# Prologue rebalanced across engines (layer-norm apply, key copies, zeroing of counts, split load of x) and message evacuation moved inside the source-row routine

A Trainium2 kernel in raw Bass, reviewed for correctness before it was run.

## The reference

~~~python
import numpy as np
import jax
import jax.numpy as jnp
def _softmax(x, axis=-1):
    return jax.nn.softmax(x, axis=axis)
def _gelu(x):
    return jax.nn.gelu(x, approximate=True)
def _silu(x):
    return jax.nn.silu(x)
def _sigmoid(x):
    return jax.nn.sigmoid(x)
def _layernorm(x, axis=-1, eps=1e-05):
    m = jnp.mean(x, axis=axis, keepdims=True)
    v = jnp.var(x, axis=axis, keepdims=True)
    return (x - m) / jnp.sqrt(v + eps)
def _scatter_add(tgt, idx, src, axis=0):
    return tgt.at[idx].add(src)
def _segment_sum(src, seg, n):
    return jax.ops.segment_sum(src, seg, n)
kernel_name = 'mk_gnn_preln_d1_gnn_r8_b7c4c7'
def setup_inputs(seed: int=0):
    np.random.seed(seed)
    _w = jnp.asarray
    def _rec_inputs():
        import jax
        import jax.numpy as jnp
        _gk = jax.random.key(seed)
        x = -0.0001126 + 1 * jax.random.normal(jax.random.fold_in(_gk, 1), (1250, 768), jnp.float32)
        src = jax.random.randint(jax.random.fold_in(_gk, 2), (40000,), 0, 1250, jnp.int32)
        dst = jax.random.randint(jax.random.fold_in(_gk, 3), (40000,), 0, 1250, jnp.int32)
        _o = jnp.argsort(dst, stable=True)
        src = src[_o]
        dst = dst[_o]
        edge_type_3 = jax.random.randint(jax.random.fold_in(_gk, 12), (40000,), 0, 3, jnp.int32)
        node_type_3 = jax.random.randint(jax.random.fold_in(_gk, 13), (1250,), 0, 3, jnp.int32)
        return (x, src, dst, edge_type_3, node_type_3)
    x, src, dst, edge_type_3, node_type_3 = _rec_inputs()
    def _L0_gnn_setup():
        import jax, jax.numpy as jnp
        import numpy as np
        NUM_NODES = 1250
        NUM_EDGES = 20000
        IN_CH = 768
        TYPE_DIM = 128
        HID = 768
        OUT = 768
        NUM_REL = 3
        NUM_NODE_TYPE = 3
        def _glorot(key, shape):
            fan_in, fan_out = (shape[-2], shape[-1])
            lim = (6.0 / (fan_in + fan_out)) ** 0.5
            return jax.random.uniform(key, shape, jnp.float32, -lim, lim)
        def rgcn_conv(h, src, dst, edge_type, w_rel, w_root, bias):
            num_nodes = h.shape[0]
            xw = jnp.einsum('nd,rde->rne', h, w_rel)
            msg = xw[edge_type, src]
            onehot = jax.nn.one_hot(edge_type, NUM_REL, dtype=h.dtype)
            count = jax.ops.segment_sum(onehot, dst, num_segments=num_nodes)
            inv = jnp.where(count > 0, 1.0 / jnp.maximum(count, 1.0), 0.0)
            msg = msg * inv[dst, edge_type][:, None]
            agg = jax.ops.segment_sum(msg, dst, num_segments=num_nodes)
            return agg + h @ w_root + bias
        key = jax.random.key(seed)
        ks = jax.random.split(key, 16)
        d1 = IN_CH + TYPE_DIM
        inp = {'x': jax.random.normal(ks[0], (NUM_NODES, IN_CH), jnp.float32), 'node_type': jax.random.randint(ks[1], (NUM_NODES,), 0, NUM_NODE_TYPE, jnp.int32), 'edge_index': jax.random.randint(ks[2], (2, NUM_EDGES), 0, NUM_NODES, jnp.int32), 'edge_type': jax.random.randint(ks[3], (NUM_EDGES,), 0, NUM_REL, jnp.int32), 'node_emb': jax.random.normal(ks[4], (NUM_NODE_TYPE, TYPE_DIM), jnp.float32), 'w_rel1': _glorot(ks[5], (NUM_REL, d1, d1)), 'w_root1': _glorot(ks[6], (d1, d1)), 'b1': jnp.zeros((d1,), jnp.float32), 'w_rel2': _glorot(ks[7], (NUM_REL, d1, HID)), 'w_root2': _glorot(ks[8], (d1, HID)), 'b2': jnp.zeros((HID,), jnp.float32), 'w_rel3': _glorot(ks[9], (NUM_REL, HID, OUT)), 'w_root3': _glorot(ks[10], (HID, OUT)), 'b3': jnp.zeros((OUT,), jnp.float32)}
        return inp
    _L0_gnn_all = _L0_gnn_setup()
    _L0_gnn_in = {k: v for k, v in _L0_gnn_all.items() if k in ('node_emb', 'w_rel1', 'w_root1', 'b1', 'w_rel2', 'w_root2', 'b2', 'w_rel3', 'w_root3', 'b3')}
    del _L0_gnn_all
    return {'x': x, 'src': src, 'dst': dst, 'edge_type_3': edge_type_3, 'node_type_3': node_type_3, 'L0_gnn_node_emb': _L0_gnn_in['node_emb'], 'L0_gnn_w_rel1': _L0_gnn_in['w_rel1'], 'L0_gnn_w_root1': _L0_gnn_in['w_root1'], 'L0_gnn_b1': _L0_gnn_in['b1'], 'L0_gnn_w_rel2': _L0_gnn_in['w_rel2'], 'L0_gnn_w_root2': _L0_gnn_in['w_root2'], 'L0_gnn_b2': _L0_gnn_in['b2'], 'L0_gnn_w_rel3': _L0_gnn_in['w_rel3'], 'L0_gnn_w_root3': _L0_gnn_in['w_root3'], 'L0_gnn_b3': _L0_gnn_in['b3']}
def reference(x, src, dst, edge_type_3, node_type_3, L0_gnn_node_emb, L0_gnn_w_rel1, L0_gnn_w_root1, L0_gnn_b1, L0_gnn_w_rel2, L0_gnn_w_root2, L0_gnn_b2, L0_gnn_w_rel3, L0_gnn_w_root3, L0_gnn_b3):
    import jax
    import jax.numpy as jnp
    def _L0_gnn_ref(x, node_type, edge_index, edge_type, node_emb, w_rel1, w_root1, b1, w_rel2, w_root2, b2, w_rel3, w_root3, b3):
        import jax, jax.numpy as jnp
        import numpy as np
        NUM_NODES = 1250
        NUM_EDGES = 20000
        IN_CH = 768
        TYPE_DIM = 128
        HID = 768
        OUT = 768
        NUM_REL = 3
        NUM_NODE_TYPE = 3
        def _glorot(key, shape):
            fan_in, fan_out = (shape[-2], shape[-1])
            lim = (6.0 / (fan_in + fan_out)) ** 0.5
            return jax.random.uniform(key, shape, jnp.float32, -lim, lim)
        def rgcn_conv(h, src, dst, edge_type, w_rel, w_root, bias):
            num_nodes = h.shape[0]
            xw = jnp.einsum('nd,rde->rne', h, w_rel)
            msg = xw[edge_type, src]
            onehot = jax.nn.one_hot(edge_type, NUM_REL, dtype=h.dtype)
            count = jax.ops.segment_sum(onehot, dst, num_segments=num_nodes)
            inv = jnp.where(count > 0, 1.0 / jnp.maximum(count, 1.0), 0.0)
            msg = msg * inv[dst, edge_type][:, None]
            agg = jax.ops.segment_sum(msg, dst, num_segments=num_nodes)
            return agg + h @ w_root + bias
        src, dst = (edge_index[0], edge_index[1])
        h = jnp.concatenate([x, node_emb[node_type]], axis=-1)
        h = jax.nn.relu(rgcn_conv(h, src, dst, edge_type, w_rel1, w_root1, b1))
        h = jax.nn.relu(rgcn_conv(h, src, dst, edge_type, w_rel2, w_root2, b2))
        h = jax.nn.relu(rgcn_conv(h, src, dst, edge_type, w_rel3, w_root3, b3))
        return h
    edge_index = jnp.stack([src, dst])
    h = jnp.maximum(_layernorm(x, axis=-1), 0.0)
    x = x + _L0_gnn_ref(h, node_type_3, edge_index, edge_type_3, L0_gnn_node_emb, L0_gnn_w_rel1, L0_gnn_w_root1, L0_gnn_b1, L0_gnn_w_rel2, L0_gnn_w_root2, L0_gnn_b2, L0_gnn_w_rel3, L0_gnn_w_root3, L0_gnn_b3)
    return x
_drawn_inputs = setup_inputs
def setup_inputs(seed=0):
    import zlib
    import numpy as np
    out = dict(_drawn_inputs(seed))
    spreads = {'L0_gnn_b1': (0.0, 0.1), 'L0_gnn_b2': (0.0, 0.1), 'L0_gnn_b3': (0.0, 0.1)}
    factors = {}
    for name, (base, spread) in spreads.items():
        noise = np.random.default_rng([zlib.crc32(name.encode()), seed]).standard_normal(out[name].shape)
        drawn = base * np.exp(spread * noise) if base else spread * noise
        out[name] = jnp.asarray(drawn.astype(out[name].dtype))
    for name, factor in factors.items():
        out[name] = (out[name] * factor).astype(out[name].dtype)
    return out
~~~

## The kernel before

This version passed the check below.

Parts that the change does not touch are left out, as marked.

~~~python
from contextlib import ExitStack
import concourse.bass as bass
from concourse import mybir
P = 128
N = 1250
NODE_TILES = (N + P - 1) // P
FULL_ROWS = (NODE_TILES - 1) * P
LAST_ROWS = N - FULL_ROWS
IN_CH = 768
TYPE_DIM = 128
RELS = 3
MATS = RELS + 1
EDGES = 40000
K_TILES = (7, 7, 6)
T = (7, 6, 6)
LAYERS = 3
FIRST = (0, T[0], T[0] + T[1])
BLOCKS = sum(T)
CHUNKS = ((0, 417), (417, 417), (834, 416))
CHUNK = 417
BANK = 512
H0_CHUNKS = tuple((c, min(BANK, N - c)) for c in range(0, N, BANK))
SUB = 125
SUBS = 2
GROUPS = EDGES // (SUB * SUBS)
HALVES = 2
GP = GROUPS // HALVES
HE = EDGES // GP
WIN = 12
WIN_COLS = NODE_TILES * RELS * WIN
N_PAD = 1264
LAST_WIN = N_PAD - WIN
RING = 4
FAR_STEPS = 7
SCANS0 = K_TILES[0]
EARLY = 2
ROUNDS = GROUPS // RING
ROUNDS_FIRST = 3
ROUNDS_SPLIT = 2
EARLY_ROUNDS = NODE_TILES + K_TILES[0] + ROUNDS_SPLIT
TINY = 1e-30
EXPONENT = 0x7F800000
INVERSE_BITS = float(254 << 23)
TOP = 2.0 ** 14
K_BOUND = 1024.0
LN_BOUND = 27.8
EPS = 1e-5
# ... lines 48 to 50 left out
ALU = mybir.AluOpType
ACT = mybir.ActivationFunctionType
AX = mybir.AxisListType
RMAX = bass.bass_isa.ReduceOp.max
RING_CREDIT = RING
BANK_CREDIT = 2
SLOT_CREDIT = 4
STORE_CREDIT = 64
RESID_CREDIT = 32
DONE_CREDIT = 1
SRC_CREDIT = 1
SRC_B_CREDIT = 1
SCAN_INC = 2 * 16
OWN_INC = MATS * 16
OWN0 = 2
IN0 = 2 * OWN_INC
LAST = LAYERS - 1
START = (EARLY, 0, 1)
ROOT_SET = 1
# ... lines 70 to 80 left out
class Steps:
    def __init__(self, eng, semaphore):
        self.eng, self.semaphore, self.base, self.count = eng, semaphore, 0, 0
    def then(self, instruction):
        self.count += 1
        instruction.then_inc(self.semaphore, 1)
        self.eng.wait_ge(self.semaphore, self.base + self.count)
def gnn_kernel(nc, x, src, dst, edge_type, node_type, node_emb,
               w_rel1, w_root1, b1, w_rel2, w_root2, b2, w_rel3, w_root3, b3, out):
# ... lines 90 to 92 left out
    with ExitStack() as ctx:
        def sb(name, shape, dt):
            return ctx.enter_context(nc.sbuf_tensor(name, shape, dt))
        def sem(name):
            return ctx.enter_context(nc.semaphore(name))
# ... lines 98 to 161 left out
        row_i = flat_i[0:1, used:used + GROUPS].bitcast(I32)
        used += GROUPS
        most_i = flat_i[0:1, used:used + 1].bitcast(I32)
        far = flat_i[0:SUB, used + 2:used + 10]
        ring_keys = flat_i[0:SUB, used + 10:used + 10 + RING]
        gate = flat_i[0:SUB, used + 14:used + 15 + RING]
        shifts = flat_i[0:SUB, used + 20:used + 21]
        assert used + 21 <= RELS * N
        src_squares = part[0:SUB, 0:RING * P // 2].bitcast(F16).rearrange("p (s c) -> p s c", s=RING)
        resid = flat_b[:, 0:2 * NODE_TILES * P].rearrange("p (s j c) -> p s j c", s=2, j=NODE_TILES)
        pair = ctx.enter_context(nc.psum_tensor("pair", [P, 2, BANK], F32))
        trio = ctx.enter_context(nc.psum_tensor("trio", [P, 2, 3, BANK], F32))
        edges_in, x_in, small_in = sem("edges_in"), sem("x_in"), sem("small_in")
        consts_made, counts_zeroed = sem("consts_made"), sem("counts_zeroed")
        keys_made, keys_turned, keys_kept = sem("keys_made"), sem("keys_turned"), sem("keys_kept")
        rows_made, rows_kept = sem("rows_made"), sem("rows_kept")
        main_hot, src_hot, ring_keyed = sem("main_hot"), sem("src_hot"), sem("ring_keyed")
        src_squared, src_hot_b = sem("src_squared"), sem("src_hot_b")
        group_counted, group_added = sem("group_counted"), sem("group_added")
        far_hot, far_counted, far_added = sem("far_hot"), sem("far_counted"), sem("far_added")
        counts_done = sem("counts_done")
        degrees_ready, degrees_taken, inverted = sem("degrees_ready"), sem("degrees_taken"), sem("inverted")
        var_ready, std_ready, x_normed = sem("var_ready"), sem("std_ready"), sem("x_normed")
        h0_ready, h0_hi, h0_lo = sem("h0_ready"), sem("h0_hi"), sem("h0_lo")
        scan_in, scan_used = (sem("scan_in_a"), sem("scan_in_b")), sem("scan_used")
        w_in, w_hi, w_used = sem("w_in"), sem("w_hi"), sem("w_used")
        max_local, max_over_all, scales_ready = sem("max_local"), sem("max_over_all"), sem("scales_ready")
        msg_ready, msg_hi, msg_split = sem("msg_ready"), sem("msg_hi"), sem("msg_split")
        root_ready, root_taken = sem("root_ready"), sem("root_taken")
        rel_ready, rel_taken, rel_added = sem("rel_ready"), sem("rel_taken"), sem("rel_added")
        h_scaled, h_hi, block_done = sem("h_scaled"), sem("h_hi"), sem("block_done")
        resid_in, out_turned, out_added, stored = sem("resid_in"), sem("out_turned"), sem("out_added"), sem("stored")
        bias_turned = sem("bias_turned")
        dve_step, far_step = sem("dve_step"), sem("far_step")
        def own_view(l, half):
            ks = 4 if half == 0 else K_TILES[l] - 4
            return ks, w_raw[:, 0:ks * MATS * P]
        block = ctx.enter_context(nc.Block())
        @block.sync
        def _(sp):
            for a, arr in enumerate((dst, src, edge_type)):
                sp.dma_start(ed[:, a], arr.rearrange("(h p i) -> p h i", h=HALVES, p=GP)
                             ).then_inc(edges_in, 16)
            for r in range(RELS):
                sp.dma_start(type_i[r:r + 1, :], node_type.rearrange("(a n) -> a n", a=1)
                             ).then_inc(small_in, 16)
            sp.dma_start(emb, node_emb).then_inc(small_in, 16)
            for l in range(LAYERS):
                sp.dma_start(bias_rows[FIRST[l]:FIRST[l] + T[l], :],
                             bias[l].rearrange("(t p) -> t p", p=P)).then_inc(small_in, 16)
            sp.dma_start(x_sb[:, 0:NODE_TILES - 1, :],
                         x[0:FULL_ROWS, :].rearrange("(j p) c -> p j c", p=P)).then_inc(x_in, 16)
            sp.dma_start(x_sb[0:LAST_ROWS, NODE_TILES - 1, :], x[FULL_ROWS:N, :]).then_inc(x_in, 16)
            def load_scan(l, kt, half):
                cols = T[l] * P
                for q in range(2):
                    sp.dma_start(w_raw[:, q * cols:(q + 1) * cols],
                                 mats[l][2 * half + q][bass.ds(kt * P, P), :]).then_inc(w_in, 16)
            def load_own(l, t, half):
                ks, raw = own_view(l, half)
                view = raw.rearrange("p (k m e) -> p k m e", k=ks, m=MATS)
# ... lines 223 to 226 left out
            for n in range(SCANS0):
                if n >= 2:
                    sp.wait_ge(scan_used, n - 1)
                for m in range(MATS):
                    sp.dma_start(scan_bufs[n % 2][:, m * T[0] * P:(m + 1) * T[0] * P],
                                 mats[0][m][n * P:(n + 1) * P, :]).then_inc(scan_in[n % 2], 16)
            sp.wait_ge(rows_kept, 1)
            load_own(0, 0, 0)
            sp.wait_ge(w_used, 1)
            load_own(0, 0, 1)
            def block_loads(l, t, next_l, next_t):
                before = used_before(l, t)
                for half in range(scans(l)):
                    sp.wait_ge(w_used, before + half)
                    load_scan(l + 1, t, half)
                if l == LAST:
                    slot = sp.snap(t % 2)
                    sp.wait_ge(stored, 32 * t + STORE_CREDIT - 32)
                    sp.wait_ge(resid_in, 32 * t + RESID_CREDIT)
                    for j0, nj, rows in ((0, NODE_TILES - 1, P), (NODE_TILES - 1, 1, LAST_ROWS)):
                        sp.dma_start(
# ... lines 248 to 250 left out
                if next_l is not None:
                    for half in range(2):
                        sp.wait_ge(w_used, before + scans(l) + half)
                        load_own(next_l, next_t, half)
            for l in range(LAYERS):
                if l == LAST:
                    sp.wait_ge(root_ready, FIRST[LAST])
                with sp.Fori(0, T[l] - 1) as t:
                    block_loads(l, t, l, t + 1)
                block_loads(l, T[l] - 1, l + 1 if l < LAST else None, 0)
        @block.gpsimd
        def _(pool):
            pool.iota(iota_i, [[1, WIN_COLS]], base=0, channel_multiplier=0).then_inc(consts_made, 1)
            pool.iota(part_id_i, [[0, 1]], base=0, channel_multiplier=1).then_inc(consts_made, 1)
            pool.memset(ident[:], 1.0).then_inc(consts_made, 1)
            pool.wait_ge(consts_made, 3)
            pool.affine_select(out=ident[:], in_=ident[:], compare_op=ALU.is_equal, fill=0.0, base=0,
                               pattern=[[-1, P]], channel_multiplier=1).then_inc(consts_made, 1)
            pool.memset(ones_h[:], 1.0).then_inc(consts_made, 1)
            pool.memset(one[:], 1.0).then_inc(consts_made, 1)
            pool.memset(counts[:, NODE_TILES // 2:], 0.0).then_inc(counts_zeroed, 1)
            def join(n):
                pool.wait_ge(max_local, n)
                pool.partition_all_reduce(over_all[:], local[:], P, RMAX).then_inc(max_over_all, 1)
            join(1)
            join(2)
            pool.wait_ge(keys_kept, 2)
            with pool.Fori(0, GROUPS // RING) as it:
                pool.wait_ge(src_hot, it * RING + SRC_CREDIT)
                pool.tensor_copy(ring_keys, keys_t[:, 1, 0, bass.ds(it * RING, RING)]).then_inc(ring_keyed, 1)
                pool.wait_ge(ring_keyed, it + 1)
                pool.tensor_tensor(gate[:, RING:RING + 1], ident[0:SUB, 0:1], ident[0:SUB, 0:1], ALU.mult)
                for slot in range(RING):
                    g = it * RING + slot
                    pool.wait_ge(group_counted, g + RING_CREDIT - RING + 1)
                    pool.tensor_tensor(gate[:, slot:slot + 1], ident[0:SUB, 0:1], ident[0:SUB, 0:1], ALU.mult)
                    pool.tensor_scalar(ring_src[0:SUB, slot, 0, :], iota_h[0:SUB, 0:P],
                                       ring_keys[:, slot:slot + 1], None, ALU.is_equal).then_inc(src_hot, 1)
            for n in range(3, 7):
                join(n)
        @block.scalar
        def _(act):
            act.wait_ge(var_ready, 1)
            nc.scalar.activation(std, var_eps, ACT.Sqrt).then_inc(std_ready, 1)
            for k in range(K_TILES[0]):
                act.wait_ge(h0_ready, k + 1)
                for c, (c0, cw) in enumerate(H0_CHUNKS):
                    last = nc.scalar.activation(h_a[:, 0, k, c0:c0 + cw], trio[:, k % 2, c, 0:cw],
                                                ACT.Relu if k < IN_CH // P else ACT.Copy)
                last.then_inc(h0_hi, 1)
            def split_w(l, t, half, in_count):
                ks, raw = own_view(l, half)
                act.wait_ge(w_in, in_count)
                nc.scalar.activation(
                    w_split[:, 4 * half:4 * half + ks, 0].rearrange("p k m e -> p k (m e)"),
                    raw.rearrange("p (k e) -> p k e", k=ks), ACT.Copy, scale=sc[:, l, W_SCALE:W_SCALE + 1]
                ).then_inc(w_hi, 1)
            def source_rows(it):
                act.wait_ge(src_hot_b, it * RING + SRC_B_CREDIT)
                for slot in range(RING):
                    g = it * RING + slot
                    nc.scalar.activation(src_squares[:, slot, :], iota_h[0:SUB, 0:P], ACT.Square, scale=-1.0,
                                         bias=keys_t[:, 1, 1, bass.ds(g, 1)]).then_inc(src_squared, 1)
                for slot in range(RING):
                    g = it * RING + slot
                    act.wait_ge(src_squared, g + 1)
                    act.wait_ge(group_counted, g + RING_CREDIT - RING + 1)
                    nc.scalar.activation(ring_src[0:SUB, slot, 1, :], src_squares[:, slot, :], ACT.Relu, scale=-1.0,
                                         bias=one[0:SUB]).then_inc(src_hot_b, 1)
            act.wait_ge(scales_ready, w_scaled_at(0))
            split_w(0, 0, 0, OWN_INC)
            for n in range(ROUNDS_FIRST):
                source_rows(n)
            split_w(0, 0, 1, IN0)
            source_rows(ROUNDS_FIRST)
            def store(t):
                act.wait_ge(out_added, t + 1)
                act.wait_ge(stored, 32 * t + STORE_CREDIT)
                slot = act.snap(t % 2)
                for j0, nj, rows in ((0, NODE_TILES - 1, P), (NODE_TILES - 1, 1, LAST_ROWS)):
# ... lines 331 to 333 left out
                    ).then_inc(stored, 16)
            def high_message(l, g, j, bank, rows, msgs):
                act.wait_ge(msg_ready, NODE_TILES * g + j + 1)
                nc.scalar.activation(msgs[0][0:rows, bass.ds(j, 1), :].rearrange("p j e -> p (j e)"),
                                     pair[0:rows, bank, 0:RELS * P], ACT.Copy,
# ... lines 339 to 342 left out
            def take_root(l, g, to, from_set=ROOT_SET):
                act.wait_ge(root_ready, g + 1)
                for c, (c0, cw) in enumerate(CHUNKS):
                    last = nc.scalar.activation(to[:, c0:c0 + cw], trio[:, from_set, c, 0:cw], ACT.Identity,
# ... lines 347 to 349 left out
            def split_next(l, t, next_l, next_t):
                act.wait_ge(scales_ready, w_scaled_at(next_l))
                for half in range(2):
                    split_w(next_l, next_t, half, in_before(l, t) + scans(l) * SCAN_INC + (half + 1) * OWN_INC)
            def high_h(l, t, done):
                act.wait_ge(h_scaled, FIRST[l] + t + 1)
                nc.scalar.activation(h_in[l + 1][:, 0, bass.ds(t, 1), :].rearrange("p k n -> p (k n)"),
                                     done[:], ACT.Copy).then_inc(h_hi, 1)
            def act_block(l, t, next_l, next_t, stores):
                g = FIRST[l] + t
# ... lines 360 to 362 left out
                if l < LAST:
                    act.wait_ge(block_done, g + DONE_CREDIT)
                take_root(l, g, acc)
                if next_l is not None:
                    split_next(l, t, next_l, next_t)
                if l < LAST:
                    high_h(l, t, acc)
            for l in range(LAYERS):
                act.wait_ge(scales_ready, m_scaled_at(l))
                if l == 0:
                    for b in range(EARLY):
                        ahead = ROUNDS_FIRST + b * EARLY_ROUNDS + 1
                        with act.Fori(0, NODE_TILES // 2 - 1) as jj:
                            for bank in range(2):
                                source_rows(ahead + 2 * jj + bank)
                                high_message(0, b, 2 * jj + bank, bank, P, early_msgs[b])
                        for j in range(NODE_TILES - 2, NODE_TILES):
                            source_rows(ahead + j)
                            high_message(0, b, j, j % 2, P if j < NODE_TILES - 1 else LAST_ROWS, early_msgs[b])
                        ahead += NODE_TILES
                        with act.Fori(ahead, ahead + K_TILES[0]) as it:
                            source_rows(it)
                        ahead += K_TILES[0]
                        take_root(0, b, early_accs[b], 0)
                        if b:
                            high_h(0, b - 1, early_accs[b - 1])
                        for half in range(2):
                            split_w(0, b + 1, half, in_before(0, b) + scans(0) * SCAN_INC + (half + 1) * OWN_INC)
                            if b < EARLY - 1:
                                source_rows(ahead + half)
                    high_h(0, EARLY - 1, early_accs[EARLY - 1])
                if l == LAST:
                    act.wait_ge(block_done, FIRST[LAST] + DONE_CREDIT)
                    act_block(l, 0, l, 1, False)
                with act.Fori(START[l], T[l] - 1) as t:
                    act_block(l, t, l, t + 1, l == LAST)
                act_block(l, T[l] - 1, l + 1 if l < LAST else None, 0, l == LAST)
            store(T[LAST] - 1)
            act.wait_ge(stored, 32 * T[LAST] + STORE_CREDIT)
        @block.vector
        def _(dve):
            steps = Steps(dve, dve_step)
            then = steps.then
            V = nc.vector
            V.memset(counts[:, 0:NODE_TILES // 2], 0.0).then_inc(counts_zeroed, 1)
            dve.wait_ge(edges_in, 48)
            d_i = ed[:, 0]
            src_f = ed[:, 1].rearrange("p h i -> p (h i)")
            rel_f = ed[:, 2].rearrange("p h i -> p (h i)")
            flat = [keys[:, a].rearrange("p h u i -> p (h u i)") for a in range(4)]
            V.tensor_scalar(src_hi, src_f, 7, None, ALU.logical_shift_right)
            V.tensor_scalar(src_lo, src_f, P - 1, None, ALU.bitwise_and)
            V.tensor_reduce(highest, d_i, AX.X, ALU.max)
            then(V.tensor_reduce(lowest, d_i, AX.X, ALU.min))
# ... lines 417 to 429 left out
            V.tensor_scalar(flat[0], key_tmp, -1.0, None, ALU.add).then_inc(keys_made, 1)
            dve.wait_ge(small_in, 16 * (RELS + 1 + LAYERS))
            dve.wait_ge(consts_made, 6)
            dve.wait_ge(bias_turned, 1)
# ... lines 434 to 438 left out
            V.tensor_reduce(local[:, 1:2], bias_sb[:], AX.X, ALU.max,
                            apply_absolute_value=True).then_inc(max_local, 1)
            def c_(l, k):
                return sc[:, l, k:k + 1]
            def scale_of(l, bound, scale, back):
# ... lines 444 to 450 left out
            V.tensor_copy(bias_max[:], over_all[:, 1:2])
            then(V.tensor_scalar(c_(0, B1), over_all[:, 0:1], LN_BOUND, None, ALU.max))
            then(scale_of(0, B1, H_SCALE, H_BACK))
            then(V.tensor_tensor(c_(0, H_TOP), c_(0, B1), c_(0, H_SCALE), ALU.mult))
            V.tensor_copy(local[:, 0:1], c_(0, H_TOP)).then_inc(scales_ready, 1)
            V.tensor_scalar(hot_type, type_i, part_id[0:RELS], c_(0, H_SCALE)[0:RELS],
                            ALU.is_equal, ALU.mult).then_inc(x_normed, 1)
            def scan_first(n):
                dve.wait_ge(scan_in[n % 2], (n // 2 + 1) * MATS * 16)
                V.tensor_reduce(tile_max[:, n:n + 1], scan_bufs[n % 2], AX.X, ALU.max,
                                apply_absolute_value=True).then_inc(scan_used, 1)
            dve.wait_ge(x_in, 32)
            for j in range(NODE_TILES):
                rows = P if j < NODE_TILES - 1 else LAST_ROWS
                for s in range(2):
                    V.bn_stats(stats[0:rows, j, 6 * s:6 * s + 6], x_sb[0:rows, j, 384 * s:384 * s + 384])
            if LAST_ROWS < P:
                V.memset(mean_var[:, NODE_TILES - 1, :], 1.0)
            then(V.tensor_copy(local[:, 1:2], bias_max[:]))
            for j in range(NODE_TILES):
                rows = P if j < NODE_TILES - 1 else LAST_ROWS
                ins = V.bn_aggr(mean_var[0:rows, j, :], stats[0:rows, j, :])
            then(ins)
            V.tensor_scalar(var_eps, mean_var[:, :, 1], EPS, None, ALU.add).then_inc(var_ready, 1)
            dve.wait_ge(std_ready, 1)
            then(V.reciprocal(rstd, std))
            then(V.tensor_tensor(newton, rstd, rstd, ALU.mult))
            then(V.tensor_tensor(newton2, newton, var_eps, ALU.mult))
            then(V.tensor_scalar(newton, newton2, -0.5, 1.5, ALU.mult, ALU.add))
            then(V.tensor_tensor(newton2, newton, rstd, ALU.mult))
            then(V.tensor_scalar(rstd, newton2, c_(0, H_SCALE), None, ALU.mult))
            for j in range(NODE_TILES):
                rows = P if j < NODE_TILES - 1 else LAST_ROWS
                ins = V.tensor_scalar(x_sb[0:rows, j, :], x_sb[0:rows, j, :], mean_var[0:rows, j, 0:1],
                                      rstd[0:rows, j:j + 1], ALU.subtract, ALU.mult)
            ins.then_inc(x_normed, 1)
            scan_first(0)
            scan_first(1)
            for a in range(4):
                dve.wait_ge(keys_turned, a + 1)
                V.tensor_copy(keys_t[:, a], trio[0:SUB, a % 2, a // 2, 0:SUBS * GROUPS].rearrange(
                    "p (u g) -> p u g", u=SUBS)).then_inc(keys_kept, 1)
            dve.wait_ge(rows_made, 1)
            then(V.tensor_copy(row_f, pair[0:1, 0, 0:2 * GROUPS].rearrange("p (a g) -> p a g", a=2)))
            V.tensor_copy(row_i, row_f[:, 0, :])
            then(V.tensor_reduce(most_f, row_f[:, 1, :], AX.X, ALU.max))
            V.tensor_copy(most_i, most_f).then_inc(rows_kept, 1)
            for k in range(K_TILES[0]):
                dve.wait_ge(h0_hi, k + 1)
                for c, (c0, cw) in enumerate(H0_CHUNKS):
                    if k < IN_CH // P:
                        ins = V.scalar_tensor_tensor(out=h_a[:, 1, k, c0:c0 + cw], in0=trio[:, k % 2, c, 0:cw],
                                                     scalar=0.0, in1=h_a[:, 0, k, c0:c0 + cw],
                                                     op0=ALU.max, op1=ALU.subtract)
                    else:
                        ins = V.tensor_tensor(h_a[:, 1, k, c0:c0 + cw], trio[:, k % 2, c, 0:cw],
                                              h_a[:, 0, k, c0:c0 + cw], ALU.subtract)
                ins.then_inc(h0_lo, 1)
                if k + 2 < SCANS0:
                    scan_first(k + 2)
            def hot_rows(g, slot):
                dve.wait_ge(group_counted, g + RING_CREDIT - RING + 1)
                for u in range(SUBS):
                    ins = V.tensor_scalar(ring_main[0:SUB, slot, u, :], iota_h[0:SUB, :],
                                          keys_t[:, 0, u, bass.ds(g, 1)], None, ALU.is_equal)
                ins.then_inc(main_hot, 1)
            def add_window(bank, first):
                view = counts[:, :, :, bass.ds(first, WIN)]
                return V.tensor_tensor(view, view, trio[:, 1, bank, 0:WIN_COLS].rearrange(
                    "p (j r d) -> p j r d", j=NODE_TILES, r=RELS), ALU.add)
            def first_of(g, groups=1):
                return nc.values_load_multi_w_load_instructions(
                    row_i[0:1, bass.ds(g, groups)], engines=(mybir.EngineType.DVE,), min_val=0, max_val=N - 1,
                    skip_runtime_bounds_check_because="minima of dst, whose values number the N nodes")[1]
            def add_group(g, bank, first):
                dve.wait_ge(group_counted, g + RING_CREDIT + 1)
                dve.wait_ge(group_added, g + BANK_CREDIT)
                add_window(bank, first).then_inc(group_added, 1)
            def scan(in_count, cols, at):
                dve.wait_ge(w_in, in_count)
# ... lines 531 to 544 left out
            def message_scales(l):
# ... lines 546 to 552 left out
                if l < LAST:
# ... lines 554 to 559 left out
                    ins = scale_of(l + 1, B2, H_SCALE, H_BACK)
                ins.then_inc(scales_ready, 1)
                dve.wait_ge(scales_ready, m_scaled_at(l))
            def low_w(l, half, nth_hi):
# ... lines 564 to 566 left out
                V.scalar_tensor_tensor(out=to[:, :, 1].rearrange("p k m e -> p k (m e)"),
                                       in0=raw.rearrange("p (k e) -> p k e", k=ks), scalar=c_(l, W_SCALE),
                                       in1=to[:, :, 0].rearrange("p k m e -> p k (m e)"),
                                       op0=ALU.mult, op1=ALU.subtract).then_inc(w_used, 1)
            def low_message(l, g, j, bank, rows, msgs):
                dve.wait_ge(msg_hi, NODE_TILES * g + j + 1)
                hi, lo = (m[0:rows, bass.ds(j, 1), :].rearrange("p j e -> p (j e)") for m in msgs)
                V.scalar_tensor_tensor(out=lo, in0=pair[0:rows, bank, 0:RELS * P],
                                       scalar=c_(l, M_SCALE)[0:rows], in1=hi,
                                       op0=ALU.mult, op1=ALU.subtract).then_inc(msg_split, 1)
            def scan_next(l, t, half):
                scan(in_before(l, t) + (half + 1) * SCAN_INC, T[l + 1] * P, 2 * t + half)
            def count_round(it):
                firsts = first_of(it * RING, RING)
                for slot in range(RING):
                    g = it * RING + slot
                    add_group(g, slot % 2, firsts[slot])
                    hot_rows(g + RING, slot)
            weight_scales(0, 2)
            message_scales(0)
            dve.wait_ge(counts_zeroed, 2)
            dve.wait_ge(rows_kept, 1)
            for slot in range(RING):
                hot_rows(slot, slot)
            for n in range(ROUNDS_FIRST):
                count_round(n)
                if n < 2:
                    low_w(0, n, n + 1)
            for b in range(EARLY):
                base = ROUNDS_FIRST + b * EARLY_ROUNDS
                for half in range(2):
                    with dve.Fori(2 * half, 2 * half + 2) as jj:
                        for bank in range(2):
                            count_round(base + 2 * jj + bank)
                            low_message(0, b, 2 * jj + bank, bank, P, early_msgs[b])
                    scan_next(0, b, half)
# ... lines 603 to 615 left out
            with dve.If(most > 0):
                dve.wait_ge(group_added, GROUPS + BANK_CREDIT)
                far_steps = Steps(dve, far_step)
                with dve.Fori(0, GROUPS) as g:
                    first = first_of(g)[0]
                    with dve.Fori(1, most + 1) as s:
# ... lines 622 to 636 left out
                        for u in range(SUBS):
                            V.tensor_scalar(ring_main[0:SUB, 0, u, :], iota_h[0:SUB, :], key[:, u:u + 1],
                                            None, ALU.is_equal)
                            ins = V.tensor_scalar(ring_src[0:SUB, 0, u, :], iota_h[0:SUB, 0:P],
                                                  keys_t[:, 1, u, bass.ds(g, 1)], None, ALU.is_equal)
                        ins.then_inc(far_hot, 1)
                        dve.wait_ge(far_counted, v)
                        add_window(0, start).then_inc(far_added, 1)
                        dve.wait_ge(far_added, v)
            dve.wait_ge(group_added, GROUPS + BANK_CREDIT)
            V.memset(local[:, 1:2], 0.0).then_inc(counts_done, 1)
            for r in range(RELS):
                dve.wait_ge(degrees_ready, r + 1)
                for c, (c0, cw) in enumerate(CHUNKS):
                    ins = V.tensor_scalar(inv[:, r, c0:c0 + cw], trio[:, r % 2, c, 0:cw], 1.0, None, ALU.max)
                ins.then_inc(degrees_taken, 1)
                if r == 0:
                    dve.wait_ge(degrees_taken, 1)
# ... lines 655 to 670 left out
            def add_residual(t):
# ... lines 672 to 674 left out
                for bank, (j0, nj, rows) in enumerate(((0, 4, P), (4, 4, P), (8, 1, P), (9, 1, LAST_ROWS))):
                    view = resid[0:rows, bass.ds(slot, 1), j0:j0 + nj, :].rearrange("p s j c -> p (s j c)")
                    at = (j0 % 4) * P
                    ins = V.tensor_tensor(view, view, trio[0:rows, 0, j0 // 4, at:at + nj * P], ALU.add)
                ins.then_inc(out_added, 1)
            def add_block(l, t, to, next_l, nth_hi, flip=ROOT_SET, inverts=False):
                g = FIRST[l] + t
# ... lines 682 to 697 left out
                V.tensor_tensor(h_next[:, 1, bass.ds(t, 1), :].rearrange("p k n -> p (k n)"), to[:],
                                h_next[:, 0, bass.ds(t, 1), :].rearrange("p k n -> p (k n)"),
                                ALU.subtract).then_inc(block_done, 1)
            def last_relu():
                V.tensor_scalar(acc[:], acc[:], 0.0, None, ALU.max).then_inc(h_scaled, 1)
# ... lines 703 to 731 left out
        def _(pe):
            M = nc.tensor
# ... lines 734 to 742 left out
            pe.wait_ge(consts_made, 6)
            pe.wait_ge(small_in, 16 * (RELS + 1 + LAYERS))
            M.transpose(pair[:, 1, 0:BLOCKS], bias_rows, ident[0:BLOCKS, 0:BLOCKS]).then_inc(bias_turned, 1)
            pe.wait_ge(keys_made, 1)
            for a in range(4):
                for u in range(SUBS):
                    for h in range(HALVES):
                        at = u * GROUPS + h * GP
                        last = M.transpose(trio[0:SUB, a % 2, a // 2, at:at + GP], keys[:, a, h, u, :],
                                           ident[0:GP, 0:GP])
                last.then_inc(keys_turned, 1)
            for a, col in enumerate((lowest, extra)):
                for h in range(HALVES):
                    at = a * GROUPS + h * GP
                    last = M.matmul(pair[0:1, 0, at:at + GP], col[:, h:h + 1], ident[0:GP, 0:GP],
                                    start=True, stop=True, skip_group_check=True)
            last.then_inc(rows_made, 1)
            pe.wait_ge(keys_kept, 4)
            pe.wait_ge(x_normed, 2)
            for k in range(K_TILES[0]):
                if k >= 2:
                    pe.wait_ge(h0_lo, k - 1)
                if k < IN_CH // P:
                    for j in range(NODE_TILES):
                        rows = P if j < NODE_TILES - 1 else LAST_ROWS
                        at = (j % 4) * P
                        last = M.transpose(trio[:, k % 2, j // 4, at:at + rows],
                                           x_sb[0:rows, j, k * P:(k + 1) * P], ident[0:rows, 0:rows])
                else:
                    for c, (c0, cw) in enumerate(H0_CHUNKS):
                        last = M.matmul(trio[:, k % 2, c, 0:cw], emb, hot_type[:, c0:c0 + cw],
                                        start=True, stop=True)
                last.then_inc(h0_ready, 1)
            def count(slot, bank):
                for u in range(SUBS):
                    ins = M.matmul(trio[:, 1, bank, 0:WIN_COLS], ring_src[0:SUB, slot, u, :],
                                   ring_main[0:SUB, slot, u, :], start=(u == 0), stop=(u == SUBS - 1))
                return ins
            def count_round(it, beside=()):
                for slot in range(RING):
                    g = it * RING + slot
# ... lines 784 to 788 left out
                    if slot < len(beside):
                        beside[slot]()
            def messages(l, g, j, bank, rows, w_count, shares=1):
                passes = [(k, n, ph, pw) for k in range(K_TILES[l])
                          for n, (ph, pw) in enumerate(((0, 0), (0, 1), (1, 0)))]
# ... lines 794 to 834 left out
            def gathering(g, msgs, flip=ROOT_SET):
                pe.wait_ge(msg_split, NODE_TILES * (g + 1) - 1 + BANK_CREDIT)
                for r in range(RELS):
# ... lines 838 to 846 left out
                    else:
                        pe.wait_ge(rel_taken, 9 * g + (3 if r == 2 else 0) + SLOT_CREDIT)
                    slot = (r + 1 + flip) % 2
                    gather_tile(msgs, r, slot, 0, P, True, False)
# ... lines 851 to 853 left out
                    if r == 0:
                        pe.wait_ge(msg_split, NODE_TILES * (g + 1) + BANK_CREDIT)
                    gather_tile(msgs, r, slot, NODE_TILES - 1, LAST_ROWS, False, True).then_inc(rel_ready, 1)
            def turn_out(t):
                pe.wait_ge(h_scaled, FIRST[LAST] + t + 1)
# ... lines 859 to 892 left out
            for b in range(EARLY):
# ... lines 894 to 910 left out
                last_passes = root_passes(K_TILES[0] - 1, False, True)
                last_passes[-1] = lambda: root_pass(0, K_TILES[0] - 1, 2, False, True, 0).then_inc(root_ready, 1)
                count_round(base + K_TILES[0] - 1, last_passes)
                base += K_TILES[0]
# ... lines 915 to 942 left out
_INS = ['x', 'src', 'dst', 'edge_type_3', 'node_type_3', 'L0_gnn_node_emb', 'L0_gnn_w_rel1', 'L0_gnn_w_root1',
        'L0_gnn_b1', 'L0_gnn_w_rel2', 'L0_gnn_w_root2', 'L0_gnn_b2', 'L0_gnn_w_rel3', 'L0_gnn_w_root3', 'L0_gnn_b3']
_OUTS = [((N, 768), 'float32')]
def kernel(**inputs):
# ... lines 947 to 952 left out
    for name in _INS:
        a = _np.ascontiguousarray(inputs[name])
        arrays[f"in_{name}_dram"] = a
        args.append(nc.dram_tensor(f"in_{name}_dram", a.shape, _mybir.dt.from_np(a.dtype), kind="ExternalInput").ap())
    for i, (shape, dtype) in enumerate(_OUTS):
        dt = _mybir.dt.from_np(_np.dtype(dtype))
        args.append(nc.dram_tensor(f"out_{i}_dram", shape, dt, kind="ExternalOutput").ap())
# ... lines 960 to 964 left out
~~~

## The change

The change shortens the prologue by taking work off the Vector engine. GpSimd now clears all of `counts` and normalises the last three node tiles, and the Scalar engine copies the transposed keys out of PSUM. The load of `x` is split so that batch statistics can start after the first four tiles. In the early blocks the Scalar engine evacuates a message tile before the last one-hot slot of the next round, so that low halves and later messages can start sooner.

~~~diff
--- before.py
+++ after.py
@@ -31,8 +31,11 @@
 N_PAD = 1264
 LAST_WIN = N_PAD - WIN
 RING = 4
 FAR_STEPS = 7
+DVE_NORMS = 7
+ZEROED_FIRST = 4
+X_FIRST = 4
 SCANS0 = K_TILES[0]
 EARLY = 2
 ROUNDS = GROUPS // RING
 ROUNDS_FIRST = 3
@@ -170,9 +173,9 @@
         src_squares = part[0:SUB, 0:RING * P // 2].bitcast(F16).rearrange("p (s c) -> p s c", s=RING)
         resid = flat_b[:, 0:2 * NODE_TILES * P].rearrange("p (s j c) -> p s j c", s=2, j=NODE_TILES)
         pair = ctx.enter_context(nc.psum_tensor("pair", [P, 2, BANK], F32))
         trio = ctx.enter_context(nc.psum_tensor("trio", [P, 2, 3, BANK], F32))
-        edges_in, x_in, small_in = sem("edges_in"), sem("x_in"), sem("small_in")
+        edges_in, x_first_in, x_in, small_in = sem("edges_in"), sem("x_first_in"), sem("x_in"), sem("small_in")
         consts_made, counts_zeroed = sem("consts_made"), sem("counts_zeroed")
         keys_made, keys_turned, keys_kept = sem("keys_made"), sem("keys_turned"), sem("keys_kept")
         rows_made, rows_kept = sem("rows_made"), sem("rows_kept")
         main_hot, src_hot, ring_keyed = sem("main_hot"), sem("src_hot"), sem("ring_keyed")
@@ -180,9 +183,9 @@
         group_counted, group_added = sem("group_counted"), sem("group_added")
         far_hot, far_counted, far_added = sem("far_hot"), sem("far_counted"), sem("far_added")
         counts_done = sem("counts_done")
         degrees_ready, degrees_taken, inverted = sem("degrees_ready"), sem("degrees_taken"), sem("inverted")
-        var_ready, std_ready, x_normed = sem("var_ready"), sem("std_ready"), sem("x_normed")
+        var_ready, std_ready, stats_ready, x_normed = sem("var_ready"), sem("std_ready"), sem("stats_ready"), sem("x_normed")
         h0_ready, h0_hi, h0_lo = sem("h0_ready"), sem("h0_hi"), sem("h0_lo")
         scan_in, scan_used = (sem("scan_in_a"), sem("scan_in_b")), sem("scan_used")
         w_in, w_hi, w_used = sem("w_in"), sem("w_hi"), sem("w_used")
         max_local, max_over_all, scales_ready = sem("max_local"), sem("max_over_all"), sem("scales_ready")
@@ -195,8 +198,12 @@
         dve_step, far_step = sem("dve_step"), sem("far_step")
         def own_view(l, half):
             ks = 4 if half == 0 else K_TILES[l] - 4
             return ks, w_raw[:, 0:ks * MATS * P]
+        def normalise(eng, j):
+            rows = P if j < NODE_TILES - 1 else LAST_ROWS
+            return eng.tensor_scalar(x_sb[0:rows, j, :], x_sb[0:rows, j, :], mean_var[0:rows, j, 0:1],
+                                     rstd[0:rows, j:j + 1], ALU.subtract, ALU.mult)
         block = ctx.enter_context(nc.Block())
         @block.sync
         def _(sp):
             for a, arr in enumerate((dst, src, edge_type)):
@@ -208,10 +215,12 @@
             sp.dma_start(emb, node_emb).then_inc(small_in, 16)
             for l in range(LAYERS):
                 sp.dma_start(bias_rows[FIRST[l]:FIRST[l] + T[l], :],
                              bias[l].rearrange("(t p) -> t p", p=P)).then_inc(small_in, 16)
-            sp.dma_start(x_sb[:, 0:NODE_TILES - 1, :],
-                         x[0:FULL_ROWS, :].rearrange("(j p) c -> p j c", p=P)).then_inc(x_in, 16)
+            sp.dma_start(x_sb[:, 0:X_FIRST, :],
+                         x[0:X_FIRST * P, :].rearrange("(j p) c -> p j c", p=P)).then_inc(x_first_in, 16)
+            sp.dma_start(x_sb[:, X_FIRST:NODE_TILES - 1, :],
+                         x[X_FIRST * P:FULL_ROWS, :].rearrange("(j p) c -> p j c", p=P)).then_inc(x_in, 16)
             sp.dma_start(x_sb[0:LAST_ROWS, NODE_TILES - 1, :], x[FULL_ROWS:N, :]).then_inc(x_in, 16)
             def load_scan(l, kt, half):
                 cols = T[l] * P
                 for q in range(2):
@@ -267,13 +276,17 @@
             pool.affine_select(out=ident[:], in_=ident[:], compare_op=ALU.is_equal, fill=0.0, base=0,
                                pattern=[[-1, P]], channel_multiplier=1).then_inc(consts_made, 1)
             pool.memset(ones_h[:], 1.0).then_inc(consts_made, 1)
             pool.memset(one[:], 1.0).then_inc(consts_made, 1)
-            pool.memset(counts[:, NODE_TILES // 2:], 0.0).then_inc(counts_zeroed, 1)
             def join(n):
                 pool.wait_ge(max_local, n)
                 pool.partition_all_reduce(over_all[:], local[:], P, RMAX).then_inc(max_over_all, 1)
             join(1)
+            pool.memset(counts[:, 0:ZEROED_FIRST], 0.0).then_inc(counts_zeroed, 1)
+            pool.wait_ge(stats_ready, 1)
+            for j in range(DVE_NORMS, NODE_TILES):
+                normalise(pool, j).then_inc(x_normed, 1)
+            pool.memset(counts[:, ZEROED_FIRST:], 0.0).then_inc(counts_zeroed, 1)
             join(2)
             pool.wait_ge(keys_kept, 2)
             with pool.Fori(0, GROUPS // RING) as it:
                 pool.wait_ge(src_hot, it * RING + SRC_CREDIT)
@@ -291,8 +304,12 @@
         @block.scalar
         def _(act):
             act.wait_ge(var_ready, 1)
             nc.scalar.activation(std, var_eps, ACT.Sqrt).then_inc(std_ready, 1)
+            for a in range(4):
+                act.wait_ge(keys_turned, a + 1)
+                nc.scalar.activation(keys_t[:, a], trio[0:SUB, a % 2, a // 2, 0:SUBS * GROUPS].rearrange(
+                    "p (u g) -> p u g", u=SUBS), ACT.Copy).then_inc(keys_kept, 1)
             for k in range(K_TILES[0]):
                 act.wait_ge(h0_ready, k + 1)
                 for c, (c0, cw) in enumerate(H0_CHUNKS):
                     last = nc.scalar.activation(h_a[:, 0, k, c0:c0 + cw], trio[:, k % 2, c, 0:cw],
@@ -304,16 +321,18 @@
                 nc.scalar.activation(
                     w_split[:, 4 * half:4 * half + ks, 0].rearrange("p k m e -> p k (m e)"),
                     raw.rearrange("p (k e) -> p k e", k=ks), ACT.Copy, scale=sc[:, l, W_SCALE:W_SCALE + 1]
                 ).then_inc(w_hi, 1)
-            def source_rows(it):
+            def source_rows(it, between=None):
                 act.wait_ge(src_hot_b, it * RING + SRC_B_CREDIT)
                 for slot in range(RING):
                     g = it * RING + slot
                     nc.scalar.activation(src_squares[:, slot, :], iota_h[0:SUB, 0:P], ACT.Square, scale=-1.0,
                                          bias=keys_t[:, 1, 1, bass.ds(g, 1)]).then_inc(src_squared, 1)
                 for slot in range(RING):
                     g = it * RING + slot
+                    if slot == RING - 1 and between is not None:
+                        between()
                     act.wait_ge(src_squared, g + 1)
                     act.wait_ge(group_counted, g + RING_CREDIT - RING + 1)
                     nc.scalar.activation(ring_src[0:SUB, slot, 1, :], src_squares[:, slot, :], ACT.Relu, scale=-1.0,
                                          bias=one[0:SUB]).then_inc(src_hot_b, 1)
@@ -373,13 +392,13 @@
                     for b in range(EARLY):
                         ahead = ROUNDS_FIRST + b * EARLY_ROUNDS + 1
                         with act.Fori(0, NODE_TILES // 2 - 1) as jj:
                             for bank in range(2):
-                                source_rows(ahead + 2 * jj + bank)
-                                high_message(0, b, 2 * jj + bank, bank, P, early_msgs[b])
+                                source_rows(ahead + 2 * jj + bank, lambda: high_message(
+                                    0, b, 2 * jj + bank, bank, P, early_msgs[b]))
                         for j in range(NODE_TILES - 2, NODE_TILES):
-                            source_rows(ahead + j)
-                            high_message(0, b, j, j % 2, P if j < NODE_TILES - 1 else LAST_ROWS, early_msgs[b])
+                            source_rows(ahead + j, lambda: high_message(
+                                0, b, j, j % 2, P if j < NODE_TILES - 1 else LAST_ROWS, early_msgs[b]))
                         ahead += NODE_TILES
                         with act.Fori(ahead, ahead + K_TILES[0]) as it:
                             source_rows(it)
                         ahead += K_TILES[0]
@@ -403,9 +422,8 @@
         def _(dve):
             steps = Steps(dve, dve_step)
             then = steps.then
             V = nc.vector
-            V.memset(counts[:, 0:NODE_TILES // 2], 0.0).then_inc(counts_zeroed, 1)
             dve.wait_ge(edges_in, 48)
             d_i = ed[:, 0]
             src_f = ed[:, 1].rearrange("p h i -> p (h i)")
             rel_f = ed[:, 2].rearrange("p h i -> p (h i)")
@@ -458,10 +476,12 @@
             def scan_first(n):
                 dve.wait_ge(scan_in[n % 2], (n // 2 + 1) * MATS * 16)
                 V.tensor_reduce(tile_max[:, n:n + 1], scan_bufs[n % 2], AX.X, ALU.max,
                                 apply_absolute_value=True).then_inc(scan_used, 1)
-            dve.wait_ge(x_in, 32)
+            dve.wait_ge(x_first_in, 16)
             for j in range(NODE_TILES):
+                if j == X_FIRST:
+                    dve.wait_ge(x_in, 32)
                 rows = P if j < NODE_TILES - 1 else LAST_ROWS
                 for s in range(2):
                     V.bn_stats(stats[0:rows, j, 6 * s:6 * s + 6], x_sb[0:rows, j, 384 * s:384 * s + 384])
             if LAST_ROWS < P:
@@ -477,20 +497,14 @@
             then(V.tensor_tensor(newton, rstd, rstd, ALU.mult))
             then(V.tensor_tensor(newton2, newton, var_eps, ALU.mult))
             then(V.tensor_scalar(newton, newton2, -0.5, 1.5, ALU.mult, ALU.add))
             then(V.tensor_tensor(newton2, newton, rstd, ALU.mult))
-            then(V.tensor_scalar(rstd, newton2, c_(0, H_SCALE), None, ALU.mult))
-            for j in range(NODE_TILES):
-                rows = P if j < NODE_TILES - 1 else LAST_ROWS
-                ins = V.tensor_scalar(x_sb[0:rows, j, :], x_sb[0:rows, j, :], mean_var[0:rows, j, 0:1],
-                                      rstd[0:rows, j:j + 1], ALU.subtract, ALU.mult)
-            ins.then_inc(x_normed, 1)
+            V.tensor_scalar(rstd, newton2, c_(0, H_SCALE), None, ALU.mult).then_inc(stats_ready, 1)
+            dve.wait_ge(stats_ready, 1)
+            for j in range(DVE_NORMS):
+                normalise(V, j).then_inc(x_normed, 1)
             scan_first(0)
             scan_first(1)
-            for a in range(4):
-                dve.wait_ge(keys_turned, a + 1)
-                V.tensor_copy(keys_t[:, a], trio[0:SUB, a % 2, a // 2, 0:SUBS * GROUPS].rearrange(
-                    "p (u g) -> p u g", u=SUBS)).then_inc(keys_kept, 1)
             dve.wait_ge(rows_made, 1)
             then(V.tensor_copy(row_f, pair[0:1, 0, 0:2 * GROUPS].rearrange("p (a g) -> p a g", a=2)))
             V.tensor_copy(row_i, row_f[:, 0, :])
             then(V.tensor_reduce(most_f, row_f[:, 1, :], AX.X, ALU.max))
@@ -585,8 +599,9 @@
             weight_scales(0, 2)
             message_scales(0)
             dve.wait_ge(counts_zeroed, 2)
             dve.wait_ge(rows_kept, 1)
+            dve.wait_ge(keys_kept, 4)
             for slot in range(RING):
                 hot_rows(slot, slot)
             for n in range(ROUNDS_FIRST):
                 count_round(n)
@@ -757,9 +772,9 @@
                     last = M.matmul(pair[0:1, 0, at:at + GP], col[:, h:h + 1], ident[0:GP, 0:GP],
                                     start=True, stop=True, skip_group_check=True)
             last.then_inc(rows_made, 1)
             pe.wait_ge(keys_kept, 4)
-            pe.wait_ge(x_normed, 2)
+            pe.wait_ge(x_normed, 1 + NODE_TILES)
             for k in range(K_TILES[0]):
                 if k >= 2:
                     pe.wait_ge(h0_lo, k - 1)
                 if k < IN_CH // P:
~~~

## The check

The check is the build for the chip, then a run in the instruction-level simulator with its race detector on. The run must end, and the outputs must be finite and agree with the reference within bounds. The ways it can end:

A. it passes
B. a data race: two accesses to the same memory (SBUF, PSUM or DRAM) that nothing orders, a PSUM bank conflict among them
C. a semaphore race: a wait that different increments can meet, or an increment or clear that is not ordered with a wait and can change what the wait sees
D. deadlock or hang: instructions wait on each other for ever, whether the build finds the cycle, the simulator stops, or the run times out
E. NaN or inf turns up in an output or on the way
F. wrong values: finite, but they differ from the reference by more than the check allows
G. a read of memory that was never written or still holds another tile's data, or an access out of bounds
H. the build refuses the kernel: no space, an operand or instruction that the hardware rules do not allow, or a check of the builder such as low-precision accumulation
I. the chip stops the program with an error

## The review, before the run

**Layer-norm apply on two engines.** Pool reads `x_sb`, `mean_var` and `rstd` for tiles 7 to 9.
- The only order is `pool.wait_ge(stats_ready, 1)`. The increment sits on the final write of `rstd`.
- That write follows `then(ins)` on the last `bn_aggr`, all `bn_stats` reads, and the DVE waits on `x_first_in` and `x_in`. The statistics, the loads and the write-after-read on `x_sb` are therefore all covered.
- DVE waits for `stats_ready` itself before its own tiles, which replaces the removed `then`.
- The engines write disjoint `j`, and tile 9 is limited to 98 rows on both sides.

**`x_normed`.** Increments are 1 (`hot_type`) + 7 (DVE) + 3 (Pool) = 11. PE waits for `1 + NODE_TILES` = 11, the full total, so no subset can satisfy it.

**`x` load.** Rows 0:512 give 4 tiles with one DMA, so 16 on `x_first_in`. Rows 512:1152 give 5 tiles and the 98-row tail is another DMA, so 32 on `x_in`. The wait at `j == X_FIRST` precedes the first read of tile 4.

**`counts`.** The ranges 0:4 and 4:10 cover all ten tiles, with two increments. DVE still waits `counts_zeroed, 2` before the first `add_window`. The old code cleared this memory at the start and needed it to stay zero, so nothing else can live there in the meantime.

**Key copies on ACT.**
- Keys go to four different banks, `trio[.., a % 2, a // 2, ..]`, 320 fp32 each. Each copy waits `keys_turned, a + 1`.
- PE waits `keys_kept, 4` before reusing `trio`, so no bank is shared in time. The Trainium skill's PSUM page makes two engines on one bank and quadrant an error.
- Pool still waits `keys_kept, 2` and reads only index 1.
- DVE lost its program order with the copies and gains `dve.wait_ge(keys_kept, 4)` before `hot_rows`.
- ACT's own later bias read of `keys_t` is ordered through `keys_kept` → PE → `h0_ready`.
- `rows_kept` no longer implies that `keys_t` is written. SP uses it only before loading `w_raw`, and PE's reads of `keys` are still finished by `rows_made`.
- A Copy of small fp32 integers keeps their values.

**Prologue waits.** `join(1)` depends on `max_local` from DVE, which comes before the norm. Sqrt needs `var_ready`, and the keys need PE work that depends only on SP's first loads and early DVE and Pool work. `join(2)` is needed only in `weight_scales`, after the h0 loop. There is no cycle.

**`between` in `source_rows`.** This is the main deadlock candidate.
- With base 3 (b=0) or 22 (b=1), ACT prepares round base+j+1. It fills slots 0 to 2, evacuates message j, then fills slot 3.
- Message j is issued beside the counts of PE round base+j. The slot 3 rows for that round came from the previous call, after message j-1.
- PE slot 2 of round base+j needs DVE past `low_message(j-1)`. That needs only ACT's evacuation of j-1, which now comes earlier. Pair bank reuse needs the split of j-2. Every edge points backwards.
- Calls cover rounds 0–3, 4–13, 14–20, 21–22, 23–32 and 33–39, which is all 40.
- The `src_squared` and `group_counted` waits for slot 3 still stand after the inserted call. `src_hot_b` increments keep their order.
- The lambdas run at once inside the call, so `jj`, `bank` and `j` are bound correctly.

**Least trust.** The buffer views in the omitted lines deserve the least trust. `keys_t` is now written while DVE uses `rstd` and `newton`. Pool may still read `mean_var` and `rstd` while DVE writes `row_f` and `tile_max`. Shared scratch there would be a race. The visible part of the scratch is cut at increasing offsets (`used += GROUPS`, then fixed distinct offsets), which speaks against overlap. The PE message code is also partly hidden, but DVE's round numbering fixes its alignment.

**Build.** Pool already runs `tensor_scalar` with a pointer scalar. Here both pointer scalars are SBUF operands, and the DVE form already paired them. Two more semaphores fit within the 256 on the core, of which some are reserved.

Chances: A 86%, B 5%, C 1%, D 3%, E 0.5%, F 2%, G 1%, H 1%, I 0.5%.
Forecast: A

## The result

The version passed the check.

## Which parts matter

Each of these was run through the same check:

- the change without its part at lines 271 to 295 (from `pool.memset(counts[:, NODE_TILES // 2:], 0.0).then_inc(counts_zeroed, `) of the kernel before: deadlocked ("DeadlockException: Deadlock detected! / simulate(): machine quiescent with 30 timeline(s) still parked — deadlock: /   core 0 I-1577: parked on SemWait { wait: SyncWait { sync_type: semaphore, id: 130, ant_name: Some("h0_hi"), wait_mode: sem_ge_imm, wait_value: Some(1), wait_reg: None }, receive_overhead_ns: 7 }")
- the change without its part at lines 481 to 761 (from `then(V.tensor_scalar(rstd, newton2, c_(0, H_SCALE), None, ALU.mult))`) of the kernel before: failed with a data race ("PsumBankConflict: PSUM bank conflict (core 0): DVE READ(trio) and the earlier Activation READ(trio) both use PSUM bank 2, partitions 0-31, and nothing orders them: the earlier instruction is Activation instruction #2 and engine DVE is only synchronized with Activation instructions through #1. Two engines may not access one 2048-byte PSUM bank within the same 32-partition quadrant at the same time, reads included and whether or not their bytes overlap (here partitions 0-124 on Activation and 0-124 on DVE): the bank is one single-ported RAM per partition a")

## Why

The changed version passed, and both runs with a part left out failed. The parts depend on each other, and the accesses are ordered as follows.

**Normalised `x_sb`.** DVE ends the statistics with `V.tensor_scalar(rstd, newton2, c_(0, H_SCALE), None, ALU.mult).then_inc(stats_ready, 1)`. Pool and DVE each wait for it before they normalise a tile, and their `j` ranges (7 to 9 and 0 to 6) are disjoint. PE waits for `1 + NODE_TILES` = 11: one from `hot_type`, seven from DVE and three from Pool. Because 11 is the full total, no subset can satisfy the wait. A PE wait left at 2 would let the transposes read tiles still being written (not run).

**Supply of the two prologue semaphores.** The run without lines 271 to 295 deadlocked. By the hunk header, line 295 is ACT's `for k in range(K_TILES[0]):`, in front of which the key copies are inserted. The run therefore most likely lacked both the Pool norms and the ACT copies.

In code order PE first meets `pe.wait_ge(keys_kept, 4)`, with no increments left, then the `x_normed` wait, with 8 of 11. Only after both does it increment `h0_ready`. ACT needs `h0_ready` before it increments `h0_hi`, and DVE needs that in its h0 loop. The message shows the end of this chain: a wait on `h0_hi` for value 1, which is trip k = 0. It is a missing increment, not a cycle, and the message does not say at which of the two waits PE stood.

**One reader per bank for the keys.** The run without lines 481 to 761 kept DVE's key copies beside ACT's. The tool reported `DVE READ(trio) and the earlier Activation READ(trio) both use PSUM bank 2`. ACT's first instruction is the `Sqrt` and its second the copy of trip a = 0. `pair` has two banks and `trio` the other six, so if `pair` comes first, bank 2 is `trio[:, 0, 0]`, the source of that trip. DVE had synchronised only through #1, which is the wait on `std_ready`. Two reads were enough to fail; in the full change DVE's copies are gone.

The reuse of `trio` by the h0 transposes stays behind `pe.wait_ge(keys_kept, 4)`. DVE's later reads of `keys_t` have their own wait for 4. They are also ordered through `keys_kept`, PE, `h0_ready`, ACT and `h0_hi`.

**Placement on each queue.** Pool's norms stand before `join(2)`. After it they could deadlock: Pool would wait for `max_local` 2. The visible call that plausibly supplies it, `weight_scales(0, 2)`, stands after DVE's h0 loop, and that loop needs PE past `x_normed` 11. ACT's key copies stand before its h0 loop. After it, ACT would wait for `h0_ready` while PE waited for `keys_kept`. Neither order was run.

**`counts`.** The ranges 0:4 and 4:10 cover all ten tiles and give two increments. DVE keeps `dve.wait_ge(counts_zeroed, 2)` before the first window is added.

**`between`.** For b = 0 the call for round 4 + j fills slots 0 to 2, evacuates message j, then fills slot 3. PE uses that slot 3 in round 4 + j. DVE needs message j in `low_message`, which follows its `count_round(3 + j)`. The evacuation now comes earlier on ACT's queue, and `high_message` itself is unchanged. The rounds add up to 0 to 39. The lambda is called inside the same trip, so `j`, `jj` and `bank` hold the right values.

**Not settled.** The `x` split, the moved memsets and `between` were not left out one at a time. The PE message schedule and the buffer views lie partly in lines left out, so for those only the pass speaks.

## On a chip

The pass does not show the chip's timing: a VectorE instruction that reads SBUF through the interface shared with GpSimd can block it, by the Trainium skill's SBUF page, so the gain from Pool's three norms is open. That it is a cost in time and not in correctness rests on that page and on the semaphores in the code. Nothing shown ran this version on a chip.

## The review in hindsight

The forecast was right. The deciding steps were the counts: "Increments are 1 (`hot_type`) + 7 (DVE) + 3 (Pool) = 11", and the key copies held as one reader per bank under `keys_kept`. The two failing runs struck these same places: one left the prologue semaphores short, the other put a second reader on a key bank.

One step was thin. "There is no cycle" rests on `join(2)` being needed only after the h0 loop, but the review did not spell out that Pool's norms must precede `join(2)`, nor ACT's key copies its h0 loop. The second follows from the visible order of the queues; the first also needs `weight_scales`, whose body is left out, to be what supplies `max_local` 2. The review also gave the new `dve.wait_ge(keys_kept, 4)` as what replaces DVE's lost program order, without noting that the `h0_hi` chain already orders DVE behind the copies. The conclusion does not change.

The place it trusted least, scratch sharing in the buffer views, showed no fault.

## What to carry to other kernels

When work moves from one engine to another, the removal on the old engine and the addition on the new one must go together: here one half alone left a wait short of increments, and the other half alone put two readers on one PSUM bank. Recount every moved semaphore over all engines against each wait. Two reads of one bank and quadrant by different engines that nothing orders are a conflict too, as the tool message says.
